# A change to a kernel

A Trainium2 kernel in raw Bass. Each change is traced through the code before it is run; then its result is given, and at the end why.

## The inputs

From the reference program:

~~~python
kernel_name = 'mk_recurrent_d1_jaxref_r8_5b6736'
_drawn_inputs = setup_inputs
def setup_inputs(seed: int=0):
    np.random.seed(seed)
    _w = jnp.asarray
    def _L0_attn_setup():
        import jax, jax.numpy as jnp
        import numpy as np
        N_HEAD = 16
        PAGE_SIZE = 32
        ROPE_THETA = 10000.0
        def _rope_tables(T, D, dtype):
            inv = 1.0 / ROPE_THETA ** (np.arange(0, D, 2, dtype=np.float32) / D)
            ang = np.outer(np.arange(T, dtype=np.float32), inv)
            return (jnp.asarray(np.cos(ang), dtype), jnp.asarray(np.sin(ang), dtype))
        def _apply_rope(x, cos, sin):
            x1 = x[..., 0::2]
            x2 = x[..., 1::2]
            c = cos[None, :, None, :]
            s = sin[None, :, None, :]
            out = jnp.stack([x1 * c - x2 * s, x1 * s + x2 * c], axis=-1)
            return out.reshape(x.shape)
        key = jax.random.key(seed)
        ks = jax.random.split(key, 6)
        B, T, E = (2, 256, 128)
        L = E // 2
        sc = lambda fan: 1.0 / np.sqrt(fan)
        return {'x': jax.random.normal(ks[0], (B, T, E), jnp.float32), 'wq': jax.random.normal(ks[1], (E, E), jnp.float32) * sc(E), 'w_down': jax.random.normal(ks[2], (E, L), jnp.float32) * sc(E), 'wk_up': jax.random.normal(ks[3], (L, E), jnp.float32) * sc(L), 'wv_up': jax.random.normal(ks[4], (L, E), jnp.float32) * sc(L), 'wo': jax.random.normal(ks[5], (E, E), jnp.float32) * sc(E)}
    _L0_attn_in = _L0_attn_setup()
    def _L0_ffn_setup():
        import jax, jax.numpy as jnp
        import numpy as np
        B, F, D, H, E, K = (4, 256, 128, 256, 8, 2)
        key = jax.random.key(seed)
        ks = jax.random.split(key, 9)
        sc = lambda k, shape, fan_in: jax.random.normal(k, shape, jnp.float32) * fan_in ** (-0.5)
        return {'x': jax.random.normal(ks[0], (B, F, D), jnp.float32), 'rw1': sc(ks[1], (D, D), D), 'rb1': jnp.zeros((D,), jnp.float32), 'rw2': sc(ks[2], (D, E), D), 'rb2': jnp.zeros((E,), jnp.float32), 'ew1': sc(ks[3], (E, D, H), D), 'eb1': jnp.zeros((E, H), jnp.float32), 'ew2': sc(ks[4], (E, H, D), H), 'eb2': jnp.zeros((E, D), jnp.float32)}
    _L0_ffn_in = _L0_ffn_setup()
    _d = {'L0_attn_x': _L0_attn_in['x'], 'L0_attn_wq': _L0_attn_in['wq'], 'L0_attn_w_down': _L0_attn_in['w_down'], 'L0_attn_wk_up': _L0_attn_in['wk_up'], 'L0_attn_wv_up': _L0_attn_in['wv_up'], 'L0_attn_wo': _L0_attn_in['wo'], 'L0_ffn_rw1': _L0_ffn_in['rw1'], 'L0_ffn_rb1': _L0_ffn_in['rb1'], 'L0_ffn_rw2': _L0_ffn_in['rw2'], 'L0_ffn_rb2': _L0_ffn_in['rb2'], 'L0_ffn_ew1': _L0_ffn_in['ew1'], 'L0_ffn_eb1': _L0_ffn_in['eb1'], 'L0_ffn_ew2': _L0_ffn_in['ew2'], 'L0_ffn_eb2': _L0_ffn_in['eb2']}
    _x0 = _d['L0_attn_x']
    _d['L0_attn_x'] = jax.random.normal(jax.random.fold_in(jax.random.key(seed), 1), (8, 512, 128), dtype=_x0.dtype)
    del _x0
    return _d
def setup_inputs(seed=0):
    import zlib
    import numpy as np
    out = dict(_drawn_inputs(seed))
    spreads = {'L0_ffn_rb1': (0.0, 0.65),
     'L0_ffn_rb2': (0.0, 0.52),
     'L0_ffn_eb1': (0.0, 0.8),
     'L0_ffn_eb2': (0.0, 0.8)}
    factors = {}
    for name, (base, spread) in spreads.items():
        noise = np.random.default_rng([zlib.crc32(name.encode()), seed]).standard_normal(out[name].shape)
        drawn = base * np.exp(spread * noise) if base else spread * noise
        out[name] = jnp.asarray(drawn.astype(out[name].dtype))
    for name, factor in factors.items():
        out[name] = (out[name] * factor).astype(out[name].dtype)
    return out
~~~

## The kernel

This version passes the check below. Parts that the changes do not touch are left out, as marked.

~~~python
from contextlib import ExitStack
import numpy as np
import concourse.bass as bass
from concourse import mybir
F32 = mybir.dt.float32
F32R = mybir.dt.float32r
I32 = mybir.dt.int32
ALU = mybir.AluOpType
ACT = mybir.ActivationFunctionType
AX = mybir.AxisListType.X
P = 128
B, T, E = 8, 512, 128
H, D = 16, 8
L = E // 2
PAGE = 32
NE, HID = 8, 256
TT = T // P
NG = 4
GH = H // NG
HALVES = HID // P
# ... lines 21 to 27 stand in the diff
EPS = 1e-5
# ... lines 29 to 40 stand in the diff
ZERO = GH * T * 2
# ... lines 42 to 119 stand in the diff
    for b in range(B):
# ... lines 121 to 138 stand in the diff
    with ctx:
        def sb(name, shape, dt=F32):
            return ctx.enter_context(nc.sbuf_tensor(name, shape, dt))
        def sem(name):
            return ctx.enter_context(nc.semaphore(name))
        def dram(name, shape):
            return nc.dram_tensor(name, shape, F32).ap()
        w_in = sb("w_in", [P, 4, E])
        w_att = sb("w_att", [P, 4, E])
        w_v = sb("w_v", [P, E])
        rw2_sb = sb("rw2_sb", [P, NE])
        rb2_bc = sb("rb2_bc", [P, NE])
        rb1_col = sb("rb1_col", [P, 1])
        turn = sb("turn", [P, 2, T])
        ident = sb("ident", [P, P])
# ... lines 154 to 161 left out
        lane_of = sb("lane_of", [P, 1])
        ones = sb("ones", [P, P])
        before = sb("before", [P, P])
# ... lines 165 to 174 stand in the diff
        roped = rope_t[:, :, 0, :]
        roped_hi = sb("roped_hi", [P, 2, T], F32R)
        roped_lo = sb("roped_lo", [P, 2, T], F32R)
        q_stack = sb("q_stack", [P, NG, T], F32R)
        k_stack = sb("k_stack", [P, NG, T])
        k_head = sb("k_head", [P, H, T], F32R)
        row_max = sb("row_max", [P, NG, TT, GH])
        neg_max = sb("neg_max", [P, NG, TT, MAX_SLOT])
        v_cols = sb("v_cols", [P, TT, H, 32])
        probs = sb("probs", [P, 2, GH, T])
        o_cols = sb("o_cols", [P, NG, T])
        inv_sum = sb("inv_sum", [P, TT, H])
# ... lines 187 to 203 stand in the diff
        place_f = sb("place_f", [P, 2, BT])
        place = sb("place", [P, 2, BT], I32)
        per_e = sb("per_e", [P, 8, NE])
# ... lines 207 to 210 left out
        kv_up = o_rows[0:L, 0:2, :].rearrange("p a e -> p (a e)")
        wd_t = o_t[0:L, 0:E]
        w_pack = dram("w_pack", (NE, P, WPACK))
# ... lines 214 to 225 stand in the diff
        k_in = [sem(f"k_in{g}") for g in range(NG)]
        neg_in = [sem(f"neg_in{g}") for g in range(NG)]
        heads_ready = [sem(f"heads_ready{g}") for g in range(NG)]
        slot_full, max_done, exp_done = sem("slot_full"), sem("max_done"), sem("exp_done")
        neg_ready, neg_rows_ready = sem("neg_ready"), sem("neg_rows_ready")
        pv_done, o_done, v_ready = sem("pv_done"), sem("o_done"), sem("v_ready")
        rows_ready, o_t_ready, s_ready, s_stored = sem("rows_ready"), sem("o_t_ready"), sem("s_ready"), sem("s_stored")
        r_ready, logits_read, gap_ready, tanh_ready = (
            sem("r_ready"), sem("logits_read"), sem("gap_ready"), sem("tanh_ready"))
# ... lines 235 to 246 stand in the diff
                   "max": max_done, "scores": exp_done, "neg_max": neg_rows_ready, "out_rows": rows_ready,
# ... lines 248 to 261 stand in the diff
                    do[kind](b, n)
        def halves_of(burst, q):
            return [k % BURST for k in tiles_of(burst) if k % BURST // 2 == q]
        block = ctx.enter_context(nc.Block())
        @block.sync
        def _(sp):
            tokens = x.rearrange("b (t p) e -> p b t e", p=P)
            tiles = x_all.rearrange("p (b t) e -> p b t e", b=B)
            sp.dma_start(tiles[:, 0], tokens[:, 0]).then_inc(s_x0, 16)
            sp.dma_start(ident[:], ident_c).then_inc(s_att_w, 16)
            sp.dma_start(w_in[:, 0, :], wq).then_inc(s_att_w, 16)
            sp.dma_start(w_in[:, 1, 0:L], w_down).then_inc(s_kv_w, 16)
            sp.dma_start(kv_up[:, 0:E], wk_up).then_inc(s_kv_w, 16)
# ... lines 275 to 306 stand in the diff
                sp.wait_ge(hi_ready, 2 * b + 2)
                rows = slice(32 * g, 32 * g + 32)
                for slot in (0, 1):
# ... lines 310 to 312 left out
                    sp.dma_start(q_stack[32 * slot:32 * slot + 32, g, :].bitcast(F32),
                                 roped_hi[rows, 0, :].bitcast(F32)).then_inc(q_in[g], 16)
                sp.wait_ge(lo_ready, 2 * b + 2)
# ... lines 316 to 323 stand in the diff
            def load(burst, k):
                if k == 0:
# ... lines 326 to 338 stand in the diff
                    sp.dma_start(y_rows[ROWS * k:ROWS * k + ROWS, :].rearrange("(a p) d -> p a d", p=P),
                                 y_out[:, k % BURST, :, :]).then_inc(y_stored, 16)
            def project(b, _):
# ... lines 342 to 354 stand in the diff
            run({"stack": stack, "neg_max": maxima, "load": load, "store_rows": store_rows, "project": project,
                 "fetch": fetch, "result": result})
            sp.wait_ge(stored, 16 * B)
        @block.tensor
        def _(pe):
            mm, turned = nc.tensor.matmul, nc.tensor.transpose
            def prep(b, n):
# ... lines 362 to 365 left out
                mm(wide[0][:, 0:2 * E], wd_t, kv_up, start=True, stop=True).then_inc(prep_pe, 1)
            def x_cols(b, n):
                pe.wait_ge(xn_ready, b + 1)
                ps = take(pe, ("x_cols", b, n))
                for t in range(TT):
                    last = turned(ps[:, 0, t * P:(t + 1) * P], xn[:, TT * b + t, :], ident[:])
                last.then_inc(slot_full, 1)
# ... lines 373 to 399 stand in the diff
                ps = take(pe, ("ranks", b, n))
                mm(ps[:, 0, 0:BT * NE], ones[:], lg[:, 2].rearrange("p t e -> p (t e)"), start=True, stop=False)
# ... lines 402 to 416 stand in the diff
                ps = take(pe, ("neg_max", b, g))
                for i in range(TT):
                    last = turned(ps[0:MAX_SLOT, 0, i * P:(i + 1) * P], neg_max[:, g, i, :], ident[:])
                last.then_inc(slot_full, 1)
            def scores(b, e):
                n, half = divmod(e, 2)
# ... lines 423 to 461 left out
            def out_cols(b, n):
                pe.wait_ge(rows_ready, 2 * b + 2)
                ps = take(pe, ("out_cols", b, n))
                for t in range(TT):
                    last = turned(ps[:, 0, t * P:(t + 1) * P], o_rows[:, t, :], ident[:])
                last.then_inc(slot_full, 1)
            def project(b, n):
                pe.wait_ge(o_t_ready, b + 1)
                ps = take(pe, ("project", b, n))
                for t in range(TT):
                    last = mm(ps[:, 0, t * E:(t + 1) * E], o_t[:, t * P:(t + 1) * P], w_in[:, 3, :], start=True, stop=True)
# ... lines 473 to 484 stand in the diff
                    pe.wait_ge(slots_ready, burst + 1)
# ... lines 486 to 492 stand in the diff
                pe.wait_ge(hidden_ready, 2 * burst + q + 1)
                ps = take(pe, ("layer2", burst, q))
                for c in halves_of(burst, q):
# ... lines 496 to 502 stand in the diff
                 "out_cols": out_cols, "project": project, "slots_in": slots_in, "layer1": layer1, "layer2": layer2})
        @block.scalar
        def _(act):
            copy, activation = nc.scalar.copy, nc.scalar.activation
# ... lines 507 to 514 left out
            def exp_table(b, n):
                load_table(ACT.Exp)
            def prep(b, n):
                act.wait_ge(prep_pe, 1)
# ... lines 519 to 532 stand in the diff
            def neg_max_t(b, g):
                ps = wait_full(act, ("neg_max", b, g))
                if b >= 1:
                    act.wait_ge(neg_in[g], 16 * b)
                elif g == 0:
                    act.wait_ge(prep_dve, 3)
                copy(neg_rows[:, g, :], ps[0:MAX_SLOT, 0, :]).then_inc(neg_rows_ready, 1)
# ... lines 540 to 566 left out
            def slots_in(burst, n):
                ps = wait_full(act, ("slots_in", burst, n))
                width = ROWS * len(tiles_of(burst))
                copy(slots_t[:, 0:width], ps[:].rearrange("p a t -> p (a t)")[:, 0:width]).then_inc(slots_ready, 1)
            def layer1(burst, q):
                ps = wait_full(act, ("layer1", burst, q))
# ... lines 573 to 584 stand in the diff
        def _(dve):
            V = nc.vector
            tt, ts, stt, reduce = V.tensor_tensor, V.tensor_scalar, V.scalar_tensor_tensor, V.tensor_reduce
            steps = [0]
            def link(ins):
                ins.then_inc(dve_step, 1)
                steps[0] += 1
# ... lines 592 to 600 stand in the diff
                dve.wait_ge(prep_pe, 2)
                V.tensor_copy(w_v[:], wide[0][:, E:2 * E])
                link(V.tensor_copy(w_att[:, 2, :], wide[0][:, 0:E]))
                for w in (0, 2):
                    pairs = w_att[:, w, :].rearrange("p (i two) -> p i two", two=2)
                    rotated = w_att[:, w + 1, :].rearrange("p (i two) -> p i two", two=2)
# ... lines 607 to 613 stand in the diff
            def row_stats(first, n):
                lo, hi = (TT, BT) if first else (0, TT)
                if first:
                    dve.wait_ge(s_x, 16 * TT)
                else:
                    dve.wait_ge(s_x0, 16)
                cut = slice(lo, hi)
# ... lines 621 to 623 left out
                even, odd = stats[:, cut, 0:3], stats[:, cut, 3:6]
                tt(mv[:, 0, cut], even[:, :, 1], odd[:, :, 1], ALU.add)
# ... lines 626 to 637 stand in the diff
            def proj(b, which):
                ps = wait_full(dve, ("proj", b, which))
                if b == 0 and which == 0:
                    dve.wait_ge(s_table, 32)
                tt(rope_t[:, which], ps[:], turn[:], ALU.mult).then_inc(rope_ready, 1)
            def split(b, which):
# ... lines 644 to 655 left out
            def heads(b, g):
# ... lines 657 to 659 left out
                if b >= 1:
                    dve.wait_ge(pv_done, NSTEP * (b - 1) + 3 * g + 3)
                for r in range(GH):
# ... lines 663 to 671 stand in the diff
                stt(out=neg_max[:, g, :, GH:2 * GH].bitcast(F32R), in0=row_max[:, g], scalar=-1.0,
                    in1=neg_max[:, g, :, 0:GH], op0=ALU.mult, op1=ALU.subtract).then_inc(neg_ready, 1)
            def pv(b, n):
                g, j = divmod(n, 3)
                if j == 2:
                    dve.wait_ge(pv_done, NSTEP * b + n + 1)
# ... lines 678 to 757 left out
            def weights(b, n):
                dve.wait_ge(tanh_ready, 1)
                ts(pair_w[:, 0, :], top[:, 5, :], -0.5, 0.5, ALU.mult, ALU.add)
                ts(pair_w[:, 1, :], top[:, 5, :], 0.5, 0.5, ALU.mult, ALU.add).then_inc(weights_ready, 1)
            def layer2(burst, q):
                ps = wait_full(dve, ("layer2", burst, q))
                if burst >= 1:
# ... lines 765 to 771 stand in the diff
                if b == 0:
                    dve.wait_ge(weights_ready, 1)
                for which in range(2):
                    for t in range(TT):
                        at = TT * b + t
                        ins = stt(out=xn[:, at, :], in0=pair_in[:, b % 2, which, t * E:(t + 1) * E],
                                  scalar=pair_w[:, which, at:at + 1], in1=xn[:, at, :], op0=ALU.mult, op1=ALU.add)
                    if which == 0:
                        link(ins)
                ins.then_inc(mixed, 1)
# ... lines 782 to 794 stand in the diff
        @block.gpsimd
        def _(pool):
            G = nc.gpsimd
            G.iota(lane[:], pattern=[[1, P]], base=0, channel_multiplier=0, allow_small_or_imprecise_dtypes=True)
            G.iota(lane_of[:], pattern=[[0, 1]], base=0, channel_multiplier=1, allow_small_or_imprecise_dtypes=True)
# ... lines 800 to 811 stand in the diff
                pool.wait_ge(xn_ready, B)
                for t in range(BT):
                    for which in range(2):
                        G.indirect_dma_start(slot_rows, bass.IndirectOffsetOnAxis(ap=place[:, which, t:t + 1], axis=0),
                                             xn[:, t, :], None).then_inc(scattered, 16)
# ... lines 817 to 852 left out
def kernel(**inputs):
# ... lines 854 to 857 left out
    for name, a in [(n, np.ascontiguousarray(inputs[n])) for n in _INS] + list(shape_constants().items()):
        arrays[f"in_{name}"] = a
        args.append(nc.dram_tensor(f"in_{name}", a.shape, mybir.dt.from_np(a.dtype), kind="ExternalInput").ap())
    args.append(nc.dram_tensor("out_0", (B, T, E), F32, kind="ExternalOutput").ap())
    build(nc, *args)
    return run_bass_kernel_spmd(nc, [arrays], core_ids=[0]).results[0]["out_0"]
~~~

## The check

Each version is built for the chip and then run in the instruction-level simulator with its race detector on. The run must end, and the outputs must be finite and agree with the reference within bounds. A version can fail by a data race, a semaphore race, a deadlock, NaN or inf, wrong values, a read of memory that it has not written, or a refusal by the build. The simulator fills memory that was never written with NaN and refuses most reads of bytes that still belong to an earlier tile.

## Change 1, to the kernel above

~~~diff
--- before.py
+++ after.py
@@ -21,7 +21,8 @@
 NL1 = NE * HALVES
 NSTEP = NG * 3
 NEXP = NSTEP * 2
-NM = GH * 2
+MAXIMA = ((0, (0, 1, 2, 3)), (1, (0, 1, 2, 3)), (2, (0, 1)), (2, (2, 3)), (3, (0, 1)), (3, (2, 3)))
+NM = len(MAXIMA)
 NMAX = NG * NM
 SCALE = float(np.float32(1.0) / np.sqrt(np.float32(D)))
 BIG = float(2.0 ** 100)
@@ -29,12 +30,13 @@
 MASK0, MAX0 = 96, 96 + 3 * TT
 MAX_SLOT = 8
 NTOP = 11
-NSLOT = 3
+NBANK = 6
 BT = B * TT
 ROWS = 256
 NTILE = (2 * B * T + NE * (ROWS - 1)) // ROWS
 MAX_FILL = B * T // ROWS
 BURST = 4
+W_RING = 2 * BURST
 NBURST = -(-NTILE // BURST)
 WPACK = HID + HALVES * E + E + HALVES
 B2, B1 = HID + HALVES * E, HID + HALVES * E + E
@@ -42,78 +44,84 @@
 DVE_GROUPS = (0, 1)
 def tiles_of(burst):
     return range(BURST * burst, min(NTILE, BURST * burst + BURST))
+def maximum(G, m):
+    return [("max", G // NG, NM * (G % NG) + m)] if G < NG * B else []
 def opening():
     seq = [("prep", 0, 0), ("stats", 0, 0), ("norm", 0, 0), ("x_cols", 0, 0), ("proj", 0, 0), ("proj", 0, 1),
            ("split", 0, 0), ("split", 0, 1)]
     seq += [("stack", 0, g) for g in range(NG)]
-    seq += [("stats", 1, 0), ("values", 0, 0), ("router", 0, 0), ("logits", 0, 0), ("norm", 1, 0), ("norm", 2, 0),
-            ("heads", 0, 0)]
+    seq += [("consts", 0, 0), ("router", 0, 0), ("stats", 1, 0)] + [("norm", b, 0) for b in range(1, B)]
+    seq += [("x_cols", 1, 0), ("values", 0, 0), ("logits", 0, 0), ("heads", 0, 0)]
     for b in range(1, B):
-        if b + 2 < B:
-            seq.append(("norm", b + 2, 0))
-        seq += [("x_cols", b, 0), ("router", b, 0), ("logits", b, 0), ("max", 0, b - 1)]
-    return seq + [("max", 0, NM - 1), ("heads", 0, 1), ("negate", 0, 0), ("neg_max", 0, 0), ("exp_table", 0, 0)]
+        seq += ([("x_cols", b + 1, 0)] if b + 1 < B else []) + [("router", b, 0)] + maximum(0, b - 1)[:b <= NM]
+        seq += [("logits", b, 0)]
+    return seq + [("exp_table", 0, 0), ("negate", 0, 0), ("heads", 0, 1), ("neg_max", 0, 0)] + maximum(1, 0) + maximum(1, 1)
 def fills(b, g):
     late, nxt = b >= 1, b + 1 < B
-    first, second, third = [], [], []
+    seq = [[], [], []]
     if g == 0:
-        first += [("values", b, 0), ("stack", b, 3)] if late else []
-        second += [("out_rows", b - 1, 0), ("out_rows", b - 1, 1)] if late else []
-        second += [("x_cols", b + 1, 1)] if nxt else []
-        third += ([("proj", b + 1, 0)] if nxt else []) + [("heads", b, 2)]
+        seq[0] += ([("values", b, 0)] if late else []) + ([("x_cols", b + 1, 1)] if nxt else [])
+        seq[1] += [("proj", b + 1, 0)] if nxt else []
+        seq[1] += [("heads", b, 2)]
+        seq[1] += [("out_rows", b - 1, 0), ("out_rows", b - 1, 1)] if late else []
+        seq[2] += [("proj", b + 1, 1), ("split", b + 1, 0)] if nxt else []
     elif g == 1:
-        first += [("proj", b + 1, 1)] if nxt else []
-        first += [("out_cols", b - 1, 0)] if late else []
-        second += [("split", b + 1, 0), ("split", b + 1, 1)] if nxt else []
-        second += [("heads", b, 3)] + ([("project", b - 1, 0)] if late else [])
-        third += [("stack", b + 1, 0)] if nxt else []
-    elif nxt:
-        first += [("stack", b + 1, g - 1)]
-        second += [("heads", b + 1, g - 2)]
-    return first, second, third
+        seq[0] += [("split", b + 1, 1), ("stack", b + 1, 0)] if nxt else []
+        seq[1] += [("heads", b, 3)]
+    elif g == 2:
+        seq[0] += [("out_cols", b - 1, 0)] if late else []
+        seq[0] += [("heads", b + 1, 0)] if nxt else []
+        seq[1] += [("stack", b + 1, 1)] if nxt else []
+        seq[1] += [("project", b - 1, 0)] if late else []
+    else:
+        seq[0] += [("heads", b + 1, 1)] if nxt else []
+        seq[1] += [("stack", b + 1, 2)] if nxt else []
+    if g == 0 and late:
+        seq[0] += [("stack", b, 3)]
+    return seq
 ROUTE = [("top", 0, n) for n in range(NTOP)] + [("gap", 0, 0), ("count", 0, 0), ("ranks", 0, 0), ("places", 0, 0),
                                                  ("scatter", 0, 0), ("weights", 0, 0)]
-FIRST_BURST = 3 * NG
-GATHER_FROM = 6 * NG
-COMBINE_FROM = 7 * NG
+FIRST_BURST = 9
+GATHER_FROM = FIRST_BURST + NBURST + 1
+COMBINE_FROM = GATHER_FROM + 3
 def window(b, g, route):
     w = NG * b + g
-    nb, ng = (b, g + 1) if g + 1 < NG else (b + 1, 0)
-    maxima = [("max", nb, NM * ng + m) for m in range(NM)] if nb < B else []
-    first, second, third = fills(b, g)
+    nb, ng = (w + 1) // NG, (w + 1) % NG
+    ahead = [maximum(w + 1, 2) + maximum(w + 1, 3), maximum(w + 1, 4) + maximum(w + 1, 5),
+             maximum(w + 2, 0) + maximum(w + 2, 1)]
     burst = w - FIRST_BURST
     run = 0 <= burst < NBURST
     seq = []
-    if 0 <= burst + 1 < NBURST and burst + 1 == 0:
-        seq += [("load", 0, k) for k in tiles_of(0)]
+    if burst == -1:
+        seq += [("load", i, k) for i in (0, 1) for k in tiles_of(i)]
     if GATHER_FROM <= w < GATHER_FROM + B:
         seq.append(("gather", w - GATHER_FROM, 0))
-    for k, fill in enumerate((first, second, third)):
+    for k, fill in enumerate(fills(b, g)):
         n = 3 * g + k
-        seq += [("scores", b, 2 * n), ("scores", b, 2 * n + 1)] + maxima[4 * k:4 * k + 2]
+        if k == 2 and run:
+            seq.append(("slots_in", burst, 0))
+        seq += [("scores", b, 2 * n)] + ahead[k][0:1] + [("scores", b, 2 * n + 1)] + ahead[k][1:2]
         if n >= 1:
             seq.append(("pv", b, n - 1))
         elif b >= 1:
             seq.append(("pv", b - 1, NSTEP - 1))
-        seq += fill + maxima[4 * k + 2:4 * k + 4]
+        if k == 1 and nb < B:
+            seq.append(("negate", nb, ng))
+        seq += fill
         for _ in range(4):
             if route:
                 seq.append(route.pop(0))
-        if k == 1:
-            if maxima:
-                seq.append(("negate", nb, ng))
-            if run:
-                seq.append(("slots_in", burst, 0))
-        if k == 2 and maxima:
+        if k == 1 and nb < B:
             seq.append(("neg_max", nb, ng))
     if run:
         seq += [("silu_table", burst, 0), ("layer1", burst, 0), ("layer1", burst, 1), ("layer2", burst, 0),
                 ("layer2", burst, 1), ("exp_table", burst + 1, 0), ("store_rows", burst, 0)]
-        if burst + 1 < NBURST:
-            seq += [("load", burst + 1, k) for k in tiles_of(burst + 1)]
-    done = w - COMBINE_FROM
-    if 0 <= done < NG:
-        seq += [("combine", 2 * done, 0), ("combine", 2 * done + 1, 0)]
+        if burst + 2 < NBURST:
+            seq += [("load", burst + 2, k) for k in tiles_of(burst + 2)]
+    if 0 <= w - COMBINE_FROM < B:
+        seq.append(("combine", w - COMBINE_FROM, 0))
+    if b == B - 1 and g >= 2:
+        seq += [("fetch", c, 0) for c in range(3 * g - 6, 3 * g - 3)]
     return seq
 def program():
     seq, route = opening(), list(ROUTE)
@@ -121,18 +129,35 @@
         for g in range(NG):
             seq += window(b, g, route)
     last = B - 1
-    seq += [("pv", last, NSTEP - 1), ("out_rows", last, 0), ("out_rows", last, 1), ("out_cols", last, 0),
-            ("project", last, 0), ("fetch", 0, 0), ("end_table", 0, 0)]
-    return seq + [("gate", b, 0) for b in range(B)] + [("result", b, 0) for b in range(B)]
+    seq += [("combine", c, 0) for c in range(max(0, NG * B - COMBINE_FROM), B)]
+    seq += [("end_table", 0, 0), ("fetch", B - 2, 0), ("pv", last, NSTEP - 1), ("gate", 0, 0), ("gate", 1, 0),
+            ("out_rows", last, 0), ("out_rows", last, 1), ("gate", 2, 0), ("gate", 3, 0), ("result", 0, 0),
+            ("out_cols", last, 0), ("gate", 4, 0), ("gate", 5, 0), ("result", 1, 0), ("result", 2, 0),
+            ("project", last, 0), ("gate", 6, 0), ("gate", 7, 0), ("fetch", last, 0)]
+    return seq + [("result", b, 0) for b in range(3, B)]
 STEPS = program()
-JOB_KINDS = ("x_cols", "proj", "values", "router", "logits", "max", "scores", "neg_max", "out_rows", "out_cols", "project",
-             "ranks", "slots_in", "layer1", "layer2")
-JOBS = [s for s in STEPS if s[0] in JOB_KINDS]
+BANKS = {"x_cols": 1, "proj": 2, "values": 1, "router": 1, "logits": 1, "max": 2, "scores": 2, "neg_max": 1, "out_rows": 2,
+         "out_cols": 1, "project": 1, "ranks": 2, "slots_in": 2, "layer1": 2, "layer2": 2}
+JOBS = [s for s in STEPS if s[0] in BANKS]
 JOB_AT = {s: j for j, s in enumerate(JOBS)}
-COUNT = {}
-for _s in STEPS:
-    COUNT[_s] = sum(1 for t in COUNT if t[0] == _s[0]) + 1
-assert len(JOB_AT) == len(JOBS) and len(COUNT) == len(STEPS)
+def counts():
+    seen, count = {}, {}
+    for s in STEPS:
+        assert s not in count, s
+        seen[s[0]] = count[s] = seen.get(s[0], 0) + 1
+    return count
+def placement():
+    at, holder, place, freed = 0, [None] * NBANK, {}, {}
+    for s in JOBS:
+        n = BANKS[s[0]]
+        at = (at + at % n) % NBANK
+        place[s] = slice(at, at + n)
+        freed[s] = sorted({h for h in holder[at:at + n] if h}, key=JOB_AT.get)
+        holder[at:at + n] = [s] * n
+        at = (at + n) % NBANK
+    return place, freed
+COUNT = counts()
+PLACE, FREED = placement()
 def build(nc, x, wq, w_down, wk_up, wv_up, wo, rw1, rb1, rw2, rb2, ew1, eb1, ew2, eb2,
           cos_t, sin_t, ident_c, key_rows, query_rows, head_mask, rank_c, out):
     ctx = ExitStack()
@@ -165,10 +190,12 @@
         steps16 = sb("steps16", [P, MAX_FILL])
         tile_no = sb("tile_no", [P, NTILE])
         xn = sb("xn", [P, BT, E])
-        x_col = sb("x_col", [P, T])
+        x_col = sb("x_col", [P, 2, T])
         stats = sb("stats", [P, BT, 6])
         mv = sb("mv", [P, 5, BT])
         mean = sb("mean", [P, BT])
+        mean_neg = sb("mean_neg", [P, BT])
+        shift = sb("shift", [P, BT])
         var_eps = sb("var_eps", [P, BT])
         rstd = sb("rstd", [P, BT])
         rope_t = sb("rope_t", [P, 2, 2, T])
@@ -187,17 +214,17 @@
         o_rows = sb("o_rows", [P, TT, E])
         o_t = sb("o_t", [P, T])
         s_sb = sb("s_sb", [P, TT, E])
-        area = sb("area", [P, BT * E])
-        x_all = area[:].rearrange("p (t e) -> p t e", e=E)
-        w_ring = area[:, 0:BURST * WPACK].rearrange("p (k w) -> p k w", k=BURST)
+        area = sb("area", [P, W_RING * (WPACK + ROWS)])
+        x_all = area[:, 0:BT * E].rearrange("p (t e) -> p t e", e=E)
+        w_ring = area[:, 0:W_RING * WPACK].rearrange("p (k w) -> p k w", k=W_RING)
         s_all = x_all
-        slots = area[:, BURST * WPACK:BURST * (WPACK + ROWS)].rearrange("p (k a d) -> p k a d", k=BURST, a=2)
+        slots = area[:, W_RING * WPACK:].rearrange("p (k a d) -> p k a d", k=W_RING, a=2)
         work = sb("work", [P, BURST * (HALVES * ROWS + ROWS)])
         hidden = work[:, 0:BURST * HALVES * ROWS].rearrange("p (k f r) -> p k f r", k=BURST, f=HALVES)
         y_out = work[:, BURST * HALVES * ROWS:].rearrange("p (k a d) -> p k a d", k=BURST, a=2)
         lg = work[:, 0:10 * BT * NE].rearrange("p (i t e) -> p i t e", i=10, t=BT)
         slots_t = sb("slots_t", [P, BURST * ROWS])
-        r_act = slots_t[:, 0:T]
+        r_act = slots_t[:].rearrange("p (a t) -> p a t", a=2)
         pair_in = sb("pair_in", [P, 2, 2, TT * E])
         top = sb("top", [P, 8, BT])
         pair_w = sb("pair_w", [P, 2, BT])
@@ -214,12 +241,13 @@
         slot_rows = dram("slot_rows", (NTILE * ROWS, E))
         y_rows = dram("y_rows", (NTILE * ROWS, E))
         s_rows = dram("s_rows", (B, P, TT * E))
-        ring = [ctx.enter_context(nc.psum_tensor(f"ring{i}", [P, 2, T], F32)) for i in range(NSLOT)]
+        ring = ctx.enter_context(nc.psum_tensor("ring", [P, NBANK, T], F32))
         wide = [ctx.enter_context(nc.psum_tensor(f"wide{i}", [P, T], F32)) for i in range(2)]
         s_x0, s_x, s_att_w, s_kv_w, s_const, s_table, s_rw, s_pack, zeroed = (
             sem(n) for n in ("s_x0", "s_x", "s_att_w", "s_kv_w", "s_const", "s_table", "s_rw", "s_pack", "zeroed"))
         prep_dve, prep_pe, prep_act, prep_pool = sem("prep_dve"), sem("prep_pe"), sem("prep_act"), sem("prep_pool")
         var_ready, rstd_ready, xn_ready = sem("var_ready"), sem("rstd_ready"), sem("xn_ready")
+        shift_ready = sem("shift_ready")
         x_col_ready, rope_ready, roped_ready = sem("x_col_ready"), sem("rope_ready"), sem("roped_ready")
         hi_ready, lo_ready = sem("hi_ready"), sem("lo_ready")
         q_in = [sem(f"q_in{g}") for g in range(NG)]
@@ -235,12 +263,13 @@
         counted, ranks_read, place_ready, tiles_ready, weights_ready = (
             sem("counted"), sem("ranks_read"), sem("place_ready"), sem("tiles_ready"), sem("weights_ready"))
         scattered = sem("scattered")
-        w_in_ring = [sem(f"w_in_ring{k}") for k in range(BURST)]
+        w_in_ring = [sem(f"w_in_ring{k}") for k in range(W_RING)]
         slots_ready, hidden_ready, y_ready, y_stored = (
             sem("slots_ready"), sem("hidden_ready"), sem("y_ready"), sem("y_stored"))
         pairs_in = [sem(f"pairs_in{k}") for k in range(2)]
-        mixed, fetched, x_again, gated, stored = (
-            sem("mixed"), sem("fetched"), sem("x_again"), sem("gated"), sem("stored"))
+        mixed, gated, stored = sem("mixed"), sem("gated"), sem("stored")
+        fetched = [sem(f"fetched{b}") for b in range(B)]
+        x_again = [sem(f"x_again{b}") for b in range(B)]
         result_ready = sem("result_ready")
         dve_step, pool_step, act_step = sem("dve_step"), sem("pool_step"), sem("act_step")
         done_of = {"x_cols": x_col_ready, "proj": rope_ready, "values": v_ready, "router": r_ready, "logits": logits_read,
@@ -248,14 +277,12 @@
                    "out_cols": o_t_ready, "project": s_ready, "ranks": ranks_read, "slots_in": slots_ready,
                    "layer1": hidden_ready, "layer2": y_ready}
         def take(pe, step):
-            j = JOB_AT[step]
-            if j >= NSLOT:
-                prev = JOBS[j - NSLOT]
+            for prev in FREED[step]:
                 pe.wait_ge(done_of[prev[0]], COUNT[prev])
-            return ring[j % NSLOT]
+            return ring[:, PLACE[step], :]
         def wait_full(eng, step):
             eng.wait_ge(slot_full, JOB_AT[step] + 1)
-            return ring[JOB_AT[step] % NSLOT]
+            return ring[:, PLACE[step], :]
         def run(do):
             for kind, b, n in STEPS:
                 if kind in do:
@@ -275,32 +302,18 @@
             sp.dma_start(kv_up[:, E:2 * E], wv_up).then_inc(s_kv_w, 16)
             sp.dma_start(turn[:, 0, :], cos_t).then_inc(s_table, 16)
             sp.dma_start(turn[:, 1, :], sin_t).then_inc(s_table, 16)
-            for t in range(TT):
-                sp.dma_start(tiles[:, 1:B, t, :], tokens[:, 1:B, t]).then_inc(s_x, 16)
             sp.dma_start(mask_sb, query_rows).then_inc(s_const, 16)
             for g in range(NG):
                 sp.dma_start(k_stack[MASK0:P, g, :], key_rows).then_inc(s_const, 16)
             sp.dma_start(hmask[:], head_mask).then_inc(s_const, 16)
+            for t in range(TT):
+                sp.dma_start(tiles[:, 1:B, t, :], tokens[:, 1:B, t]).then_inc(s_x, 16)
             sp.dma_start(rank[:], rank_c.partition_broadcast(P)).then_inc(s_rw, 16)
             sp.dma_start(rb2_bc[:], rb2.partition_broadcast(P)).then_inc(s_rw, 16)
             sp.dma_start(w_in[:, 2, :], rw1).then_inc(s_rw, 16)
             sp.dma_start(w_in[:, 3, :], wo).then_inc(s_rw, 16)
             sp.dma_start(rw2_sb[:], rw2).then_inc(s_rw, 16)
             sp.dma_start(rb1_col[:], rb1.unsqueeze(1), allow_slow_non_contiguous=True).then_inc(s_rw, 16)
-            def load_rest():
-                sp.dma_start(w_pack[:, :, 0:HID], ew1).then_inc(s_pack, 16)
-                for f in range(HALVES):
-                    sp.dma_start(w_pack[:, :, HID + f * E:HID + f * E + E],
-                                 ew2[:, f * P:(f + 1) * P, :]).then_inc(s_pack, 16)
-                    sp.dma_start(w_pack[:, :, B1 + f:B1 + f + 1],
-                                 eb1[:, f * P:(f + 1) * P].unsqueeze(2), allow_slow_non_contiguous=True).then_inc(s_pack, 16)
-                sp.dma_start(w_pack[:, :, B2:B2 + E], eb2.unsqueeze(1).to_broadcast([NE, P, E])).then_inc(s_pack, 16)
-                sp.wait_ge(prep_dve, 1)
-                per = NTILE * ROWS // P * E
-                blank, flat = probs[:].rearrange("p a h t -> p (a h t)"), slot_rows.rearrange("(p r) d -> p (r d)", p=P)
-                for a in range(0, per, ZERO):
-                    n = min(ZERO, per - a)
-                    sp.dma_start(flat[:, a:a + n], blank[:, 0:n]).then_inc(zeroed, 16)
             def stack(b, g):
                 if b >= 1:
                     sp.wait_ge(pv_done, NSTEP * (b - 1) + 3 * g + 3)
@@ -316,8 +329,6 @@
                 sp.dma_start(k_stack[64:96, g, :], roped_lo[rows, 1, :].bitcast(F32)).then_inc(k_in[g], 16)
                 sp.dma_start(q_stack[32:64, g, :].bitcast(F32),
                              roped_lo[rows, 0, :].bitcast(F32)).then_inc(q_in[g], 16)
-                if b == 0 and g == NG - 1:
-                    load_rest()
             def maxima(b, g):
                 sp.wait_ge(neg_rows_ready, NG * b + g + 1)
                 sp.dma_start(q_stack[MAX0:MAX0 + MAX_SLOT, g, :].bitcast(F32), neg_rows[:, g, :]).then_inc(neg_in[g], 16)
@@ -326,13 +337,13 @@
                     sp.wait_ge(s_pack, 16 * 6)
                     sp.wait_ge(tiles_ready, 1)
                     sp.wait_ge(scattered, 16 * 2 * BT)
-                if burst >= 1:
-                    sp.wait_ge(y_ready, 2 * burst)
+                if burst >= 2:
+                    sp.wait_ge(y_ready, 2 * burst - 2)
                 expert = sp.value_load(tile_e[0:1, k:k + 1], min_val=0, max_val=NE - 1)
-                sp.dma_start(w_ring[:, k % BURST, :],
-                             w_pack[bass.ds(expert, 1)].rearrange("o p w -> (o p) w")).then_inc(w_in_ring[k % BURST], 16)
-                sp.dma_start(slots[:, k % BURST, :, :], slot_rows[ROWS * k:ROWS * k + ROWS, :].rearrange(
-                    "(a p) d -> p a d", p=P)).then_inc(w_in_ring[k % BURST], 16)
+                sp.dma_start(w_ring[:, k % W_RING, :],
+                             w_pack[bass.ds(expert, 1)].rearrange("o p w -> (o p) w")).then_inc(w_in_ring[k % W_RING], 16)
+                sp.dma_start(slots[:, k % W_RING, :, :], slot_rows[ROWS * k:ROWS * k + ROWS, :].rearrange(
+                    "(a p) d -> p a d", p=P)).then_inc(w_in_ring[k % W_RING], 16)
             def store_rows(burst, _):
                 sp.wait_ge(y_ready, 2 * burst + 2)
                 for k in tiles_of(burst):
@@ -342,13 +353,14 @@
                 sp.wait_ge(s_ready, b + 1)
                 sp.dma_start(s_rows[b], s_sb[:].rearrange("p t e -> p (t e)")).then_inc(s_stored, 16)
             def fetch(b, _):
-                sp.wait_ge(s_stored, 16 * B)
-                sp.wait_ge(y_ready, 2 * NBURST)
-                for c in range(B):
-                    sp.dma_start(s_all[:, TT * c:TT * c + TT, :].rearrange("p t e -> p (t e)"),
-                                 s_rows[c]).then_inc(fetched, 16)
-                    half = rope_t[:].rearrange("p a c t -> p (a c) t") if c < NG else k_stack[:]
-                    sp.dma_start(half[:, c % NG, :].rearrange("p (t e) -> p t e", e=E), tokens[:, c]).then_inc(x_again, 16)
+                if b == 0:
+                    sp.wait_ge(y_ready, 2 * NBURST)
+                    sp.wait_ge(heads_ready[NG - 1], GH * B)
+                    sp.wait_ge(lo_ready, 2 * B)
+                sp.wait_ge(s_stored, 16 * b + 16)
+                sp.dma_start(s_all[:, TT * b:TT * b + TT, :].rearrange("p t e -> p (t e)"), s_rows[b]).then_inc(fetched[b], 16)
+                half = rope_t[:].rearrange("p a c t -> p (a c) t") if b < NG else k_stack[:]
+                sp.dma_start(half[:, b % NG, :].rearrange("p (t e) -> p t e", e=E), tokens[:, b]).then_inc(x_again[b], 16)
             def result(b, _):
                 sp.wait_ge(result_ready, b + 1)
                 sp.dma_start(out[b].rearrange("(t p) e -> p t e", p=P), s_all[:, TT * b:TT * b + TT, :]).then_inc(stored, 16)
@@ -373,27 +385,27 @@
             def proj(b, which):
                 pe.wait_ge(x_col_ready, COUNT[("x_cols", b, 1 if b else 0)])
                 if b == 0:
-                    pe.wait_ge(prep_dve, 3)
+                    pe.wait_ge(prep_dve, 2)
                 ps = take(pe, ("proj", b, which))
                 for term in range(2):
-                    last = mm(ps[:, term, :], w_att[:, 2 * which + term, :], x_col[:], start=True, stop=True)
+                    last = mm(ps[:, term, :], w_att[:, 2 * which + term, :], x_col[:, b % 2, :], start=True, stop=True)
                 last.then_inc(slot_full, 1)
             def values(b, n):
                 ps = take(pe, ("values", b, n))
                 for t in range(TT):
-                    last = mm(ps[:, 0, t * E:(t + 1) * E], x_col[:, t * P:(t + 1) * P], w_v[:], start=True, stop=True)
+                    last = mm(ps[:, 0, t * E:(t + 1) * E], x_col[:, b % 2, t * P:(t + 1) * P], w_v[:], start=True, stop=True)
                 last.then_inc(slot_full, 1)
             def router(b, n):
                 pe.wait_ge(x_col_ready, COUNT[("x_cols", b, 0)])
                 if b == 0:
                     pe.wait_ge(s_rw, 16 * 6)
                 ps = take(pe, ("router", b, n))
-                mm(ps[:, 0, :], w_in[:, 2, :], x_col[:], start=True, stop=True).then_inc(slot_full, 1)
+                mm(ps[:, 0, :], w_in[:, 2, :], x_col[:, b % 2, :], start=True, stop=True).then_inc(slot_full, 1)
             def logits(b, n):
                 pe.wait_ge(r_ready, b + 1)
                 ps = take(pe, ("logits", b, n))
                 for t in range(TT):
-                    last = mm(ps[:, 0, t * NE:(t + 1) * NE], r_act[:, t * P:(t + 1) * P], rw2_sb[:], start=True, stop=True)
+                    last = mm(ps[:, 0, t * NE:(t + 1) * NE], r_act[:, b % 2, t * P:(t + 1) * P], rw2_sb[:], start=True, stop=True)
                 last.then_inc(slot_full, 1)
             def ranks(b, n):
                 pe.wait_ge(counted, 1)
@@ -402,15 +414,16 @@
                 mm(ps[:, 0, 0:BT * NE], before[:], lg[:, 9].rearrange("p t e -> p (t e)"), start=False, stop=True)
                 mm(ps[:, 1, 0:NE], ones[:], lg[:, 2, BT - 1, :], start=True, stop=True).then_inc(slot_full, 1)
             def max_scores(b, m):
-                g, i, pair = m // NM, m % NM // 2, m % 2
+                g, (i, heads) = m // NM, MAXIMA[m % NM]
                 if m % NM == 0:
                     pe.wait_ge(q_in[g], 48 * b + 48)
-                pe.wait_ge(heads_ready[g], GH * b + 2 * pair + 2)
+                    pe.wait_ge(heads_ready[g], GH * b + GH)
                 ps = take(pe, ("max", b, m))
                 width = max(2, i + 1) * P
-                for r in range(2):
-                    last = mm(ps[:, r, 0:width], q_stack[0:MAX0, g, i * P:(i + 1) * P],
-                              k_head[0:MAX0, GH * g + 2 * pair + r, 0:width], start=True, stop=True)
+                for k, r in enumerate(heads):
+                    at = k * 2 * T // len(heads)
+                    last = mm(ps[:, at // T, at % T:at % T + width], q_stack[0:MAX0, g, i * P:(i + 1) * P],
+                              k_head[0:MAX0, GH * g + r, 0:width], start=True, stop=True)
                 last.then_inc(slot_full, 1)
             def neg_max_t(b, g):
                 pe.wait_ge(neg_ready, NG * b + g + 1)
@@ -473,12 +486,12 @@
                 last.then_inc(slot_full, 1)
             def slots_in(burst, n):
                 for k in tiles_of(burst):
-                    pe.wait_ge(w_in_ring[k % BURST], 32 * burst + 32)
+                    pe.wait_ge(w_in_ring[k % W_RING], 32 * (k // W_RING) + 32)
                 ps = take(pe, ("slots_in", burst, n))
                 for k in tiles_of(burst):
                     for a in range(2):
                         at = ROWS * (k % BURST) + P * a
-                        last = turned(ps[:, at // T, at % T:at % T + P], slots[:, k % BURST, a, :], ident[:])
+                        last = turned(ps[:, at // T, at % T:at % T + P], slots[:, k % W_RING, a, :], ident[:])
                 last.then_inc(slot_full, 1)
             def layer1(burst, q):
                 if q == 0:
@@ -486,7 +499,7 @@
                 ps = take(pe, ("layer1", burst, q))
                 for c in halves_of(burst, q):
                     for f in range(HALVES):
-                        last = mm(ps[:, c % 2, f * ROWS:(f + 1) * ROWS], w_ring[:, c, f * P:(f + 1) * P],
+                        last = mm(ps[:, c % 2, f * ROWS:(f + 1) * ROWS], w_ring[:, BURST * (burst % 2) + c, f * P:(f + 1) * P],
                                   slots_t[:, c * ROWS:(c + 1) * ROWS], start=True, stop=True)
                 last.then_inc(slot_full, 1)
             def layer2(burst, q):
@@ -496,7 +509,7 @@
                     for a in range(2):
                         for f in range(HALVES):
                             last = mm(ps[:, c % 2, a * E:(a + 1) * E], hidden[:, c, f, a * P:(a + 1) * P],
-                                      w_ring[:, c, HID + f * E:HID + (f + 1) * E], start=(f == 0), stop=(f == HALVES - 1))
+                                      w_ring[:, BURST * (burst % 2) + c, HID + f * E:HID + (f + 1) * E], start=(f == 0), stop=(f == HALVES - 1))
                 last.then_inc(slot_full, 1)
             run({"prep": prep, "x_cols": x_cols, "proj": proj, "values": values, "router": router, "logits": logits,
                  "ranks": ranks, "max": max_scores, "neg_max": neg_max_t, "scores": scores, "pv": pv, "out_rows": out_rows,
@@ -519,14 +532,36 @@
                 copy(wd_t, wide[0][0:L, 0:E]).then_inc(prep_act, 1)
                 act.wait_ge(prep_dve, 1)
                 load_table(ACT.Silu)
+            def consts(b, n):
+                act.dma_start(w_pack[:, :, 0:HID], ew1).then_inc(s_pack, 16)
+                for f in range(HALVES):
+                    act.dma_start(w_pack[:, :, HID + f * E:HID + f * E + E],
+                                 ew2[:, f * P:(f + 1) * P, :]).then_inc(s_pack, 16)
+                    act.dma_start(w_pack[:, :, B1 + f:B1 + f + 1],
+                                 eb1[:, f * P:(f + 1) * P].unsqueeze(2), allow_slow_non_contiguous=True).then_inc(s_pack, 16)
+                act.dma_start(w_pack[:, :, B2:B2 + E], eb2.unsqueeze(1).to_broadcast([NE, P, E])).then_inc(s_pack, 16)
+                act.wait_ge(prep_pool, 2)
+                per = NTILE * ROWS // P * E
+                blank, flat = probs[:].rearrange("p a h t -> p (a h t)"), slot_rows.rearrange("(p r) d -> p (r d)", p=P)
+                for a in range(0, per, ZERO):
+                    n = min(ZERO, per - a)
+                    act.dma_start(flat[:, a:a + n], blank[:, 0:n]).then_inc(zeroed, 16)
+            def norm(b, n):
+                if b == 0:
+                    return
+                act.wait_ge(shift_ready, 1)
+                for t in range(TT * b, TT * b + TT):
+                    last = activation(xn[:, t, :], x_all[:, t, :], ACT.Identity, scale=rstd[:, t:t + 1],
+                                      bias=shift[:, t:t + 1])
+                last.then_inc(xn_ready, 1)
             def x_cols(b, n):
                 ps = wait_full(act, ("x_cols", b, n))
-                copy(x_col[:], ps[:, 0, :]).then_inc(x_col_ready, 1)
+                copy(x_col[:, b % 2, :], ps[:, 0, :]).then_inc(x_col_ready, 1)
             def router(b, n):
                 if b == 0:
                     act.wait_ge(s_rw, 16 * 6)
                 ps = wait_full(act, ("router", b, n))
-                activation(r_act, ps[:, 0, :], ACT.Silu, bias=rb1_col[:]).then_inc(r_ready, 1)
+                activation(r_act[:, b % 2, :], ps[:, 0, :], ACT.Silu, bias=rb1_col[:]).then_inc(r_ready, 1)
             def gap(b, n):
                 act.wait_ge(gap_ready, 1)
                 activation(top[:, 5, :], top[:, 4, :], ACT.Tanh, scale=0.5).then_inc(tanh_ready, 1)
@@ -573,12 +608,12 @@
                 for c in halves_of(burst, q):
                     for f in range(HALVES):
                         last = activation(hidden[:, c, f, :], ps[:, c % 2, f * ROWS:(f + 1) * ROWS], ACT.Silu,
-                                          bias=w_ring[:, c, B1 + f:B1 + f + 1])
+                                          bias=w_ring[:, BURST * (burst % 2) + c, B1 + f:B1 + f + 1])
                 last.then_inc(hidden_ready, 1)
             def gate(b, n):
                 act.wait_ge(mixed, b + 1)
                 activation(xn[:, TT * b:TT * b + TT, :], xn[:, TT * b:TT * b + TT, :], ACT.Silu).then_inc(gated, 1)
-            run({"prep": prep, "x_cols": x_cols, "router": router, "gap": gap, "neg_max": neg_max_t, "heads": heads,
+            run({"prep": prep, "norm": norm, "consts": consts, "x_cols": x_cols, "router": router, "gap": gap, "neg_max": neg_max_t, "heads": heads,
                  "scores": scores, "out_cols": out_cols, "project": project, "silu_table": silu_table,
                  "exp_table": exp_table, "end_table": silu_table, "slots_in": slots_in, "layer1": layer1, "gate": gate})
         @block.vector
@@ -592,9 +627,7 @@
                 dve.wait_ge(dve_step, steps[0])
             V.memset(half_exp[:], -0.5)
             V.memset(table_in[:], 0.0)
-            V.memset(ones[:], 1.0)
-            V.memset(probs[:], 0.0).then_inc(prep_dve, 1)
-            link(V.memset(v_cols[:], 0.0))
+            V.memset(ones[:], 1.0).then_inc(prep_dve, 1)
             def prep(b, n):
                 dve.wait_ge(s_att_w, 32)
                 V.tensor_copy(w_att[:, 0, :], w_in[:, 0, :])
@@ -607,7 +640,9 @@
                     ts(rotated[:, :, 0], pairs[:, :, 1], -1.0, None, ALU.mult)
                     ins = V.tensor_copy(rotated[:, :, 1], pairs[:, :, 0])
                 ins.then_inc(prep_dve, 1)
+            def consts(b, n):
                 dve.wait_ge(s_const, 16 * (2 + NG))
+                dve.wait_ge(prep_pool, 2)
                 for g in range(NG):
                     V.tensor_copy(q_stack[MASK0:P, g, :], mask_sb)
                 V.memset(v_cols[:, :, :, D:D + 1], 1.0).then_inc(prep_dve, 1)
@@ -626,12 +661,16 @@
                 tt(mv[:, 1, cut], even[:, :, 1], odd[:, :, 1], ALU.subtract)
                 link(tt(mv[:, 2, cut], even[:, :, 2], odd[:, :, 2], ALU.add))
                 ts(mean[:, cut], mv[:, 0, cut], 0.5, None, ALU.mult)
+                if first:
+                    ts(mean_neg[:, cut], mv[:, 0, cut], -0.5, None, ALU.mult)
                 ts(mv[:, 3, cut], mv[:, 2, cut], 1.0 / E, EPS, ALU.mult, ALU.add)
                 link(tt(mv[:, 4, cut], mv[:, 1, cut], mv[:, 1, cut], ALU.mult))
                 stt(out=var_eps[:, cut], in0=mv[:, 4, cut], scalar=0.25, in1=mv[:, 3, cut], op0=ALU.mult,
                     op1=ALU.add).then_inc(var_ready, 1)
             def norm(b, n):
-                dve.wait_ge(rstd_ready, min(b, 1) + 1)
+                if b:
+                    return
+                dve.wait_ge(rstd_ready, 1)
                 for t in range(TT * b, TT * b + TT):
                     ins = ts(xn[:, t, :], x_all[:, t, :], mean[:, t:t + 1], rstd[:, t:t + 1], ALU.subtract, ALU.mult)
                 ins.then_inc(xn_ready, 1)
@@ -663,9 +702,9 @@
                     ts(k_head[:, GH * g + r, :], k_stack[:, g, :], hmask[:, r:r + 1], None,
                        ALU.mult).then_inc(heads_ready[g], 1)
             def max_scores(b, m):
-                g, i, pair = m // NM, m % NM // 2, m % 2
-                ps = wait_full(dve, ("max", b, m))
-                reduce(row_max[:, g, i, 2 * pair:2 * pair + 2], ps[:, :, 0:(i + 1) * P], AX, ALU.max).then_inc(max_done, 1)
+                g, (i, heads) = m // NM, MAXIMA[m % NM]
+                ps = wait_full(dve, ("max", b, m)).rearrange("p a (c w) -> p (a c) w", w=2 * T // len(heads))
+                reduce(row_max[:, g, i, heads[0]:heads[-1] + 1], ps[:, :, 0:(i + 1) * P], AX, ALU.max).then_inc(max_done, 1)
             def negate(b, g):
                 dve.wait_ge(max_done, NMAX * b + NM * (g + 1))
                 link(ts(neg_max[:, g, :, 0:GH].bitcast(F32R), row_max[:, g], -1.0, None, ALU.mult))
@@ -765,7 +804,7 @@
                     dve.wait_ge(y_stored, 16 * BURST * burst)
                 for c in halves_of(burst, q):
                     last = tt(y_out[:, c], ps[:, c % 2, 0:ROWS].rearrange("p (a d) -> p a d", a=2),
-                              w_ring[:, c, B2:B2 + E].unsqueeze(1).to_broadcast([P, 2, E]), ALU.add)
+                              w_ring[:, BURST * (burst % 2) + c, B2:B2 + E].unsqueeze(1).to_broadcast([P, 2, E]), ALU.add)
                 last.then_inc(y_ready, 1)
             def combine(b, n):
                 dve.wait_ge(pairs_in[b % 2], 16 * 2 * TT * (b // 2 + 1))
@@ -782,13 +821,13 @@
             def result(b, n):
                 both = slice(TT * b, TT * b + TT)
                 dve.wait_ge(gated, b + 1)
-                dve.wait_ge(fetched, 16 * B)
-                dve.wait_ge(x_again, 16 * B)
+                dve.wait_ge(fetched[b], 16)
+                dve.wait_ge(x_again[b], 16)
                 link(tt(s_all[:, both, :], s_all[:, both, :], xn[:, both, :], ALU.mult))
                 half = rope_t[:].rearrange("p a c t -> p (a c) t") if b < NG else k_stack[:]
                 tt(s_all[:, both, :], s_all[:, both, :], half[:, b % NG, :].rearrange("p (t e) -> p t e", e=E),
                    ALU.add).then_inc(result_ready, 1)
-            run({"prep": prep, "stats": row_stats, "norm": norm, "proj": proj, "split": split, "heads": heads,
+            run({"prep": prep, "consts": consts, "stats": row_stats, "norm": norm, "proj": proj, "split": split, "heads": heads,
                  "max": max_scores, "negate": negate, "pv": pv, "values": values, "out_rows": out_rows, "logits": logits,
                  "top": top_two, "gap": gap, "count": count, "ranks": ranks, "places": places, "weights": weights,
                  "layer2": layer2, "combine": combine, "result": result})
@@ -800,12 +839,17 @@
             G.iota(steps16[:], pattern=[[ROWS, MAX_FILL]], base=0, channel_multiplier=0,
                    allow_small_or_imprecise_dtypes=True)
             G.iota(tile_no[:], pattern=[[1, NTILE]], base=0, channel_multiplier=0,
-                   allow_small_or_imprecise_dtypes=True).then_inc(prep_pool, 1)
+                   allow_small_or_imprecise_dtypes=True)
+            G.memset(v_cols[:], 0.0).then_inc(prep_pool, 1)
+            G.memset(probs[:], 0.0).then_inc(prep_pool, 1)
             def row_stats(first, n):
                 pool.wait_ge(var_ready, first + 1)
                 pool.wait_ge(prep_dve, 1)
                 cut = slice(TT, BT) if first else slice(0, TT)
                 G.tensor_tensor(rstd[:, cut], var_eps[:, cut], half_exp[:, cut], ALU.pow).then_inc(rstd_ready, 1)
+                if first:
+                    pool.wait_ge(rstd_ready, 2)
+                    G.tensor_tensor(shift[:, cut], mean_neg[:, cut], rstd[:, cut], ALU.mult).then_inc(shift_ready, 1)
             def scatter(b, n):
                 pool.wait_ge(place_ready, 1)
                 pool.wait_ge(zeroed, 16 * -(-(NTILE * ROWS // P * E) // ZERO))
~~~

### Trace

1. The diff, in order.
 - Constants: `MAXIMA` gives NM=6 and NMAX=24; `NBANK = 6`; `W_RING = 8`.
 - The schedule (`opening`, `fills`, `window`, the tail) is reordered.
 - `placement()` hands out 1 or 2 PSUM banks per job.
 - `x_col` and `r_act` get two halves; `mean_neg`, `shift` and `shift_ready` are new; `area` grows.
 - One `ring` tensor; `fetched` and `x_again` become one semaphore per batch.
 - SP loses `load_rest`; ACT gains `consts` and `norm`; the memsets of `v_cols` and `probs` move to Pool; `prep_dve` is renumbered.
 - `load`, `slots_in`, `layer1` and `layer2` use eight slots; `fetch` is per batch.

2. Space. PSUM: `ring` takes 6 banks and `wide` 2, the 8 that exist. WPACK = 256+256+128+2 = 642, so `area` is 8·898·4 = 28736 bytes, up from 16384. The large tiles visible (k_head 32 KiB, xn 16, probs 16, work 12, area 28 and the rest) come to about 193 KiB with neg_rows taken as 8, against roughly 208 usable. Some small tiles are left out, so the exact sum cannot be formed, but the gap is above 5 KiB. Semaphores grow by about 19.

3. Bank placement. At at=5 with n=2, `at + at % n` is 6, so bank 0: pairs are always aligned and never run over the end. `FREED` lists every distinct holder of the banks taken, and `take` waits for each one's `COUNT`. A two-bank holder half replaced by a one-bank job is still listed for its other bank. Do one-bank jobs touch a second bank? `x_cols`, `values`, `router`, `logits`, `neg_max`, `out_cols` and `project` write only `ps[:, 0, ...]`; the readers printed use index 0. Two engines therefore never meet in one bank without `slot_full` or the done semaphore between them.

4. Maxima. m=0: i=0, four heads at columns 0, 256, 512, 768, width 256; bank 1 starts at head 2. The reader splits with w=256 and takes 0:128 into `row_max[:, g, 0, 0:4]`. m=2: i=2, heads 0 and 1 at 0 and 512, width 384. m=5: i=3, heads 2 and 3, width 512, into 2:4. Shapes agree, and every matmul has start and stop, so no bank clear hurts a partial sum.

5. Order of maxima and `negate`. The opening's `maximum(0,b-1)[:b<=NM]` slices by a boolean and gives m=0..5 for b=1..6. `negate(0,0)` waits for 6: met. Then group 1 m=0,1; window 0 emits m=2..5 before `negate(0,1)`, which waits for 12: exactly met. `ahead[2]` for w+2 comes after. Heads precede: g=0 emits heads(b,2) at k=1, max (b,2) at k=2; g=2 emits heads(b+1,0) at k=0, max (b+1,0) at k=2; g=1 and g=3 likewise. Each wait points backwards in STEPS.

6. Stacks. stack(b+1,0) at (b,1) k=0 needs pv(b,2), emitted just before; stack(b+1,1) at (b,2) k=1 needs pv(b,5), emitted at k=0; stack(b,3) at (b,0) k=0 needs pv(b-1,11), emitted before it. split(b+1,0) now sits at (b,0) k=2, overwriting `roped_hi` after stack(b,3) was issued. Its guards are in lines left out; stack(b,3) is earlier in program order, so a wait on it cannot deadlock.

7. `x_col` halves. x_cols(b+1) overwrites the half of b-1. ACT waits for `slot_full` of a PE job later than values/proj/router of b-1; the Trainium skill states MATMULs complete in program order, so those reads are over. values(0) comes before x_cols(2,0). `r_act`: router(b+2) follows logits(b) on PE, the same argument.

8. `prep_dve`: `ones` gives 1, prep 2, consts 3. proj now waits 2, enough for `w_att` and `w_v`. Who then orders the mask rows of `q_stack` before scores? ACT's first `neg_max_t` still waits `act.wait_ge(prep_dve, 3)` before `neg_rows_ready`, and SP's DMA raising `neg_in` follows that. The maxima read rows 0:`MAX0`, that is 0:108, mask rows included; they wait for `heads_ready[g]`, and the first of these, group 0's, is raised by DVE after consts. ACT's heads(0,2) comes after the same wait, so `hmask` and the key rows are in; DVE heads follow consts on DVE. The wait inside scores itself is left out.

9. Pool memsets. `v_cols` zero precedes the ones column through `dve.wait_ge(prep_pool, 2)`, and values(0) is after consts on DVE. `probs` zero precedes the blank DMAs through the ACT wait of 2. Count: per=9984, ZERO=4096, 3 DMAs, matching `zeroed`. `s_pack` gets 1+4+1=6. The iotas no longer carry the increment, but the later memset on the same queue does; each Q7 core starts it only after its share of the iotas. The order of exp writes after the blank reads lies in omitted lines and on an unchanged semaphore.

10. `norm` on ACT. `shift` needs `mean_neg` (written before `var_ready` 2) and `rstd` (`pool.wait_ge(rstd_ready, 2)`). x·rstd − mean·rstd equals the old formula. `xn_ready` now has two incrementing engines: could ACT's increment satisfy batch 0's wait? ACT waits on `shift_ready`, which follows DVE's second `var_ready`, which follows norm 0 on DVE. The increments are ordered; the total is 1+7=8, as scatter needs. [P,1] scale and bias are legal for ScalarE.

11. Weight ring. NTILE=39, NBURST=10, windows 9..18. Loads 0 and 1 go in at window 8, after `scattered`, which implies all `x_all` reads ended. Burst 2 waits y_ready 2, burst 0 complete; burst 9 waits 16, burst 7 complete. Tile 38: slot 6, wait 32·4+32=160, five tiles times 32. Index `BURST * (burst % 2) + c` equals k%8. Each slot's next load waits until its former use ended, so fills do not overlap across tiles.

12. Tail. gather runs at 20..27, combine at 23..30; the leftover range(9,8) is empty. Combine 7 at window 30 follows x_cols(7,1) at 24, whose reader DVE already consumed through proj. fetch 0..2 at (7,2), 3..5 at (7,3). It overwrites `s_all` after y_ready 20 and `rope_t` after lo_ready 16.

13. `k_stack` from fetch 4: only `heads_ready[3]` is waited. Could DVE's heads(7,1) still read? SP's maxima(7,1) was earlier on SP; it waits neg_rows_ready, which follows max scores of that group, which wait `heads_ready[1]` 32. Groups 0 and 2 close likewise.

14. `s_stored >= 16*b+16` is a partial count over several stores. `s_sb` is one buffer, so a store must land before ACT refills it; that wait is in lines left out. At fetch 6, project(6) was emitted in (7,2). SP then runs results 0..2, project 7, fetch 7; ACT's gates and DVE's results precede in STEPS, so nothing waits forward.

15. No fault was found. The riskiest new access is fetch into `k_stack`, closed by `sp.wait_ge(heads_ready[NG - 1], GH * B)` together with the earlier maxima waits. The residual doubt is in the guards left out, chiefly those of split, exp and `s_sb`. The forecast is a pass.

Verdict before the run: it passes the check (chance of passing: 80 in 100).

### Result

The version passed the check. It also gave the right result on a Trainium2 chip.

## Why change 1 passed

A near version failed with a semaphore race:

~~~text
SemaphoreRace: DVE (I-6858) waits for semaphore $175 fetched >= 16, which can be met by SP (I-1110) (incremented it to 16) and also by SP (I-1128) (incremented it to 112): on hardware the wait may pass after either.
~~~

From that version to this one:

~~~diff
--- before.py
+++ after.py
@@ -64,10 +64,9 @@
         seq[1] += [("proj", b + 1, 0)] if nxt else []
         seq[1] += [("heads", b, 2)]
+        seq[1] += [("out_rows", b - 1, 0), ("out_rows", b - 1, 1)] if late else []
         seq[2] += [("proj", b + 1, 1), ("split", b + 1, 0)] if nxt else []
     elif g == 1:
         seq[0] += [("split", b + 1, 1), ("stack", b + 1, 0)] if nxt else []
         seq[1] += [("heads", b, 3)]
-        seq[1] += [("out_rows", b - 1, 0)] if late else []
-        seq[2] += [("out_rows", b - 1, 1)] if late else []
     elif g == 2:
         seq[0] += [("out_cols", b - 1, 0)] if late else []
@@ -269,6 +268,7 @@
             sem("slots_ready"), sem("hidden_ready"), sem("y_ready"), sem("y_stored"))
         pairs_in = [sem(f"pairs_in{k}") for k in range(2)]
-        mixed, fetched, x_again, gated, stored = (
-            sem("mixed"), sem("fetched"), sem("x_again"), sem("gated"), sem("stored"))
+        mixed, gated, stored = sem("mixed"), sem("gated"), sem("stored")
+        fetched = [sem(f"fetched{b}") for b in range(B)]
+        x_again = [sem(f"x_again{b}") for b in range(B)]
         result_ready = sem("result_ready")
         dve_step, pool_step, act_step = sem("dve_step"), sem("pool_step"), sem("act_step")
@@ -359,7 +359,7 @@
                     sp.wait_ge(lo_ready, 2 * B)
                 sp.wait_ge(s_stored, 16 * b + 16)
-                sp.dma_start(s_all[:, TT * b:TT * b + TT, :].rearrange("p t e -> p (t e)"), s_rows[b]).then_inc(fetched, 16)
+                sp.dma_start(s_all[:, TT * b:TT * b + TT, :].rearrange("p t e -> p (t e)"), s_rows[b]).then_inc(fetched[b], 16)
                 half = rope_t[:].rearrange("p a c t -> p (a c) t") if b < NG else k_stack[:]
-                sp.dma_start(half[:, b % NG, :].rearrange("p (t e) -> p t e", e=E), tokens[:, b]).then_inc(x_again, 16)
+                sp.dma_start(half[:, b % NG, :].rearrange("p (t e) -> p t e", e=E), tokens[:, b]).then_inc(x_again[b], 16)
             def result(b, _):
                 sp.wait_ge(result_ready, b + 1)
@@ -822,6 +822,6 @@
                 both = slice(TT * b, TT * b + TT)
                 dve.wait_ge(gated, b + 1)
-                dve.wait_ge(fetched, 16 * b + 16)
-                dve.wait_ge(x_again, 16 * b + 16)
+                dve.wait_ge(fetched[b], 16)
+                dve.wait_ge(x_again[b], 16)
                 link(tt(s_all[:, both, :], s_all[:, both, :], xn[:, both, :], ALU.mult))
                 half = rope_t[:].rearrange("p a c t -> p (a c) t") if b < NG else k_stack[:]
~~~

The easiest place to break is the per-batch `fetch`. The kernel before the change also put eight DMAs on one `fetched`, but DVE waited `16 * B`, the full total, which only all eight can reach. The change lets `result` of batch 0 start while other fetches are in flight, so a partial count on a shared semaphore would no longer name a batch.

The near version did that: every fetch did `.then_inc(fetched, 16)` and DVE waited `16 * b + 16`. Fetches 0 to 5 stand in windows (7,2) and (7,3), and `("fetch", B - 2, 0)` precedes `("result", 0, 0)`. That is seven fetches, 7·16 = 112, the message's second value. I-1110 is likely fetch 0's DMA into `s_all`, and I-1128 fetch 6's.

The rule comes from the message and from the Trainium skill's DMA page: up to 16 engines finish independently, completion is not FIFO per issuing engine, and two DMAs in flight on one semaphore can fill a count before the first has landed. In the near version, stale `s_all` on a chip is therefore possible; no chip run of it is shown.

Here `dve.wait_ge(fetched[b], 16)` and `dve.wait_ge(x_again[b], 16)` each have one DMA that can meet them.

The trace in hindsight. The forecast was right. However, no step tested the lines that the near failure turns on: step 1 lists "`fetched` and `x_again` become one semaphore per batch", and step 14 examines only `s_stored` and program order. Step 15 names `k_stack` as the riskiest access, closed by `heads_ready` and the maxima waits; those reasons hold, but the shared count was the nearer danger. Steps 11 and 13 carry most of the sound part.

Steps 6, 8, 9 and 14 leaned on omitted lines: the guards of split, the wait inside scores, the exp writes and the `s_sb` refill. The pass settles these for the simulator, and the chip run gave the right result.

To carry over. When a wait for the full total of several DMAs is split into one wait per DMA, check that the increment of every other DMA on the same semaphore is ordered after the wait or after the increments that the wait counts.
